# A change to a kernel

A Trainium2 kernel in raw Bass for eight cores. Each change is traced through the code before it is run; then its result is given, and at the end why.

## The inputs

From the reference program:

~~~python
kernel_name = 'mk_prb_d1_jaxref_1024_64761f'
def setup_inputs(seed: int = 0):
    np.random.seed(seed)
    _w = jnp.asarray
    def _L0_attn_setup():
        import jax, jax.numpy as jnp
        import numpy as np
        key = jax.random.key(seed)
        ks = jax.random.split(key, 5)
        B, T, D = (4, 4096, 1024)
        x = jax.random.normal(ks[0], (B, T, D), dtype=jnp.float32)
        Wqkv = jax.random.normal(ks[1], (D, 3 * D), dtype=jnp.float32) * D ** (-0.5)
        bqkv = jax.random.normal(ks[2], (3 * D,), dtype=jnp.float32) * 0.02
        Wout = jax.random.normal(ks[3], (D, D), dtype=jnp.float32) * D ** (-0.5)
        bout = jax.random.normal(ks[4], (D,), dtype=jnp.float32) * 0.02
        return {'x': x, 'Wqkv': Wqkv, 'bqkv': bqkv, 'Wout': Wout, 'bout': bout}
    _L0_attn_in = _L0_attn_setup()
    def _L0_ffn_setup():
        import jax, jax.numpy as jnp
        import numpy as np
        D_IN, D_HID = (1024, 4096)
        def _ternary(key, shape):
            return jax.random.randint(key, shape, -1, 2).astype(jnp.float32)
        def _tlin(x, w, s):
            return jnp.einsum('bsi,oi->bso', x, w) * s
        key = jax.random.key(seed)
        ks = jax.random.split(key, 12)
        inv = lambda fan: 1.0 / np.sqrt(fan).astype(np.float32)
        return {'x': jax.random.normal(ks[0], (4, 2048, D_IN), dtype=jnp.float32), 'w1_w': _ternary(ks[1], (D_HID, D_IN)), 'w1_s': jax.random.uniform(ks[2], (D_HID,), dtype=jnp.float32) * inv(D_IN), 'w2_w': _ternary(ks[3], (D_HID, D_IN)), 'w2_s': jax.random.uniform(ks[4], (D_HID,), dtype=jnp.float32) * inv(D_IN), 'h1_w': _ternary(ks[5], (D_HID, D_HID)), 'h1_s': jax.random.uniform(ks[6], (D_HID,), dtype=jnp.float32) * inv(D_HID), 'h2_w': _ternary(ks[7], (D_HID, D_HID)), 'h2_s': jax.random.uniform(ks[8], (D_HID,), dtype=jnp.float32) * inv(D_HID), 'w3_w': _ternary(ks[9], (D_IN, D_HID)), 'w3_s': jax.random.uniform(ks[10], (D_IN,), dtype=jnp.float32) * inv(D_HID)}
    _L0_ffn_in = _L0_ffn_setup()
    _d = {
        "L0_attn_x": _L0_attn_in["x"],
        "L0_attn_Wqkv": _L0_attn_in["Wqkv"],
        "L0_attn_bqkv": _L0_attn_in["bqkv"],
        "L0_attn_Wout": _L0_attn_in["Wout"],
        "L0_attn_bout": _L0_attn_in["bout"],
        "L0_ffn_w1_w": _L0_ffn_in["w1_w"],
        "L0_ffn_w1_s": _L0_ffn_in["w1_s"],
        "L0_ffn_w2_w": _L0_ffn_in["w2_w"],
        "L0_ffn_w2_s": _L0_ffn_in["w2_s"],
        "L0_ffn_h1_w": _L0_ffn_in["h1_w"],
        "L0_ffn_h1_s": _L0_ffn_in["h1_s"],
        "L0_ffn_h2_w": _L0_ffn_in["h2_w"],
        "L0_ffn_h2_s": _L0_ffn_in["h2_s"],
        "L0_ffn_w3_w": _L0_ffn_in["w3_w"],
        "L0_ffn_w3_s": _L0_ffn_in["w3_s"],
    }
    _x0 = _d["L0_attn_x"]
    _d["L0_attn_x"] = jax.random.normal(jax.random.fold_in(jax.random.key(seed), 1), (4, 4096, 1024), dtype=_x0.dtype)
    del _x0
    return _d
~~~

## The kernel

This version passes the check below. Parts that the changes do not touch are left out, as marked.

~~~python
import numpy as np
import ml_dtypes
import concourse.bass as bass
import concourse.mybir as mybir
from concourse.bass_utils import run_bass_kernel_spmd
from contextlib import ExitStack
F32 = mybir.dt.float32
BF16 = mybir.dt.bfloat16
F16 = mybir.dt.float16
AF = mybir.ActivationFunctionType
ALU = mybir.AluOpType
B, T, D, H = 4, 4096, 1024, 4096
NCORES = 8
TT = 1024
DC = D // 128
HC = H // 128
# ... lines 17 to 22 stand in the diff
OPERAND = [
    {1: 0, 2: 2, 3: 5, 4: 6, 5: 1, 6: 3, 7: 4},
    {1: 7, 2: 9, 3: 10, 4: 3, 5: 8, 6: 0, 7: 1},
# ... lines 26 to 29 left out
NR = 9
class Ring:
# ... lines 32 to 34 left out
    def add(self, key):
        self.at[key] = len(self.items)
        self.items.append(key)
def ring_order():
    ring = Ring()
    for i in range(4):
        for kind in ("k", "q", "v"):
# ... lines 42 to 44 left out
    for t in range(2):
        for u in range(16):
            ring.add(("w1", t, u))
            ring.add(("w2", t, u))
            if t == 0 and u >= WO_FROM:
                ring.add(("wo",) + divmod(u - WO_FROM, 4))
        for g in range(NG):
            for part in ("S1", "A11", "A21", "A22", "A12"):
                ring.add((part, t, g))
# ... lines 54 to 88 stand in the diff
    x_hbm = nc.dram_tensor("x_fm", [D, T], F32, kind="ExternalInput").ap()
    wqkv = nc.dram_tensor("wqkv_t", [12, 128, 2048], F32, kind="ExternalInput").ap()
    wout = nc.dram_tensor("wout_t", [4, 128, 2048], F32, kind="ExternalInput").ap()
    w1 = nc.dram_tensor("w1_t", [16, 128, 2048], F32, kind="ExternalInput").ap()
    w2 = nc.dram_tensor("w2_t", [16, 128, 2048], F32, kind="ExternalInput").ap()
# ... lines 94 to 96 left out
    consts = nc.dram_tensor("consts", [128, 168], F32, kind="ExternalInput").ap()
    ones_h = nc.dram_tensor("ones_bf", [128, 128], BF16, kind="ExternalInput").ap()
# ... lines 99 to 101 left out
    RING = ring_order()
    PLACE, BEFORE = psum_order()
    with ExitStack() as ctx:
        en = ctx.enter_context
        cst = en(nc.sbuf_tensor("cst", [128, 168], F32))
        ones_sb = en(nc.sbuf_tensor("ones_sb", [128, 128], BF16))
        kv_acc = en(nc.sbuf_tensor("kv_acc", [128, 8], F32))
        kvp = en(nc.sbuf_tensor("kvp", [128, 8], F32))
        blk = en(nc.sbuf_tensor("blk", [128, 11 * 8192], F16))
        ring = en(nc.sbuf_tensor("ring", [128, NR * 2048], F16))
        ta = en(nc.sbuf_tensor("ta", [128, 512], F32))
        tb = en(nc.sbuf_tensor("tb", [128, 512], F32))
        tu = en(nc.sbuf_tensor("tu", [128, 512], F32))
        ps = en(nc.psum_tensor("ps", [128, 4096], F32))
        BK, BV, BO, S1C, S2C, H1C, H2C, S3C = 8, 16, 24, 32, 64, 96, 128, 160
        def block(b, lo=0, n=8192):
            return blk[:, b * 8192 + lo:b * 8192 + lo + n]
        def chunk(b, c, n=1):
            return block(b, c * 512, n * 512)
        def f32_at(b, lo, n):
            return block(b, lo // 2, 2 * n).bitcast(F32)
# ... lines 123 to 128 stand in the diff
        rstd_b = f32_at(5, 8192, TT)
        rq_b = f32_at(5, 12288, TT)
        rstdn_b = f32_at(6, 0, TT)
        prod = f32_at(6, 4096, TT)
        qbuf = [block(7), block(8)]
        xn_buf = [block(9), block(10)]
        xo = [f32_at(10, j * 4096, TT) for j in range(4)]
        sil = [ta[:, :].bitcast(F16), tb[:, :].bitcast(F16)]
        pt = [f32_at(1, j * 2048, 512) for j in range(8)]
        ot = [f32_at(3, j * 2048, 512) for j in range(8)]
        quads = blk[:, :].rearrange("p (b c t) -> p b c t", b=11, c=16)
        def rows(buf, c, n=TT):
# ... lines 141 to 155 stand in the diff
        s_po = [sem(f"s_po{j}") for j in range(4)]
        s_save = sem("s_save")
# ... lines 158 to 186 stand in the diff
            t, g = divmod(G, NG)
            layer = 0 if g < 16 else 1 if g < 32 else 2
            return t, layer, g - LAYER_BASE[layer]
# ... lines 190 to 196 left out
            return t * 12 + layer * 4 + q + 1
        def taken(key):
            kind, i, n = key
# ... lines 200 to 210 stand in the diff
                return s_var, i + 1
            if kind == "w1":
                return s_sil, i * HC + n + 1
            if kind == "w2":
                return s_A, i * HC + n + 1
            return s_add, n + 1
# ... lines 217 to 223 stand in the diff
                return s_mm[kind], i * HC + 2 * n + 2
            if kind == "wo":
                return s_wo, i * DC + 2 * n + 2
# ... lines 227 to 230 left out
        count = [0] * NR
        for pos, (kind, _, _) in enumerate(RING.items):
# ... lines 233 to 235 left out
        def landed(eng, key):
            pos = RING.at[key]
            eng.wait_ge(s_w[pos % NR], fills[pos])
            return slot(pos)
        def weight_source(kind, i, n):
            if kind in ("k", "q", "v"):
                return wqkv[{"q": 0, "k": 4, "v": 8}[kind] + n, :, :]
            if kind in ("w1", "w2", "wo"):
                return {"w1": w1, "w2": w2, "wo": wout}[kind][n, :, :]
            quarter = ("A11", "A21", "A22", "A12").index(kind)
            layer, j = where(n)[1:]
            return (h1, h2, w3)[layer][j * 4 + quarter, :, :]
        def pool_program(po):
# ... lines 249 to 254 stand in the diff
                        po.wait_ge(s_S[2], ring_done(pos - NR)[1])
                po.dma_start(out=slot(pos), in_=weight_source(kind, i, n)).then_inc(s_w[pos % NR], 16)
        def out_rows(j, q):
            return j + (4 if q in (21, 22) else 0)
        Y = [(t, j, q) for t in range(2) for j in range(4) for q in (11, 22, 21, 12)]
        Y_AT = {key: n for n, key in enumerate(Y)}
        def y_place(t, j, q):
# ... lines 262 to 279 stand in the diff
                    sp.wait_ge(s_po[n % 4], 16 * (n // 4))
                sp.dma_start(out=xo[n % 4], in_=x_hbm[c * 128:(c + 1) * 128, t * TT:(t + 1) * TT]
# ... lines 282 to 284 left out
            for n in range(2 * DC):
                t, c = divmod(n, DC)
                sp.wait_ge(s_add, n + 1)
# ... lines 288 to 291 left out
            for j in range(4):
                sp.wait_ge(s_po[j], 64)
            def load_part(n):
                t, j, q = Y[n]
                r, col = y_place(t, j, q)
                sp.dma_start(out=pt[n % 8], in_=part_h[r, col]).then_inc(s_pt[n % 8], 16)
            for t in range(2):
                sp.wait_ge(s_P[7], group_of(t, 1, 15) + 1)
                if t == 0:
                    sp.wait_ge(s_P[2], group_of(0, 1, 15) + 1)
                    sp.dma_start(out=xn_buf[0], in_=xn1_h).then_inc(s_load, 16)
                for n in range(16 * t, 16 * t + 8):
                    load_part(n)
                for n in range(16 * t, 16 * t + 16):
                    _, j, q = Y[n]
                    r, col = y_place(t, j, q)
                    sp.wait_ge(s_y[q], t * 4 + j + 1)
                    sp.dma_start(out=out_h[r, col], in_=ot[n % 8]).then_inc(s_ot[n % 8], 16)
                    if n + 8 < 16 * t + 16:
                        load_part(n + 8)
            for j in range(8):
# ... lines 313 to 323 stand in the diff
                    pe.wait_ge(s_y[11], y_count(last))
# ... lines 325 to 373 stand in the diff
                    pe.wait_ge(s_load, 16)
                for u in range(16):
                    a = landed(pe, ("w1", t, u))
                    b = landed(pe, ("w2", t, u))
# ... lines 378 to 388 stand in the diff
                    if t == 0 and u >= WO_FROM:
                        attention_out(*divmod(u - WO_FROM, 4))
            def attention_out(s, u):
# ... lines 392 to 404 stand in the diff
            def product(k, G, w, first):
                t, layer, j = where(G)
                for kc in range(16):
                    if j == 0 and k in (1, 2, 3):
                        quad = {1: 11, 2: 21, 3: 22}[k]
                        if layer > 0:
                            pe.wait_ge(s_g[quad], t * 32 + LAYER_BASE[layer - 1] + kc + 1)
                        else:
                            pe.wait_ge(s_A, t * HC + 2 * kc + (1 if k == 1 else 2))
                    if j == 0 and k >= 4 and kc % 4 == 0:
                        pe.wait_ge(s_T[{4: 4, 5: 1, 6: 2, 7: 3}[k]], t_count(t, layer, kc // 4))
# ... lines 416 to 419 left out
            def finish(G):
                t, _, g = G // NG, 0, G % NG
# ... lines 422 to 426 left out
            def group(G):
# ... lines 428 to 450 left out
                product(2, G, landed(pe, ("A12", t, g)), False)
                pe.wait_ge(s_b, G + 1)
                pe.wait_ge(s_S[3], G + 1)
# ... lines 454 to 502 stand in the diff
                if t == 1:
                    ac.wait_ge(s_y[21], 4)
                    ac.wait_ge(s_y[12], 4)
                for n in range(HC):
                    v = t * HC + n
# ... lines 508 to 514 stand in the diff
                if layer == 2:
                    return
                n = j if q in (11, 12) else j + 16
                col = (H1C, H2C)[layer] + n
                ac.wait_ge(*after)
                if G == 0 and q == 22:
                    for r in range(4):
                        ac.wait_ge(s_po[r], 64)
                ac.activation(chunk(RESULT[layer][q], j), src, AF.Gelu,
                              scale=cst[:, col:col + 1]).then_inc(s_g[q], 1)
# ... lines 525 to 527 left out
            def group(G):
# ... lines 529 to 532 left out
                ac.wait_ge(s_P[1], G + 1)
                if g > 0:
                    if where(G - 1)[1] < 2:
                        ac.wait_ge(s_g[21], result_count(G - 1))
                    else:
                        ac.wait_ge(s_y[21], y_count(G - 1))
                else:
                    ac.wait_ge(s_A, (t + 1) * HC)
                ac.activation(ta[:, :], bank(1, G), AF.Identity).then_inc(s_a, 1)
# ... lines 542 to 598 stand in the diff
                ve.wait_ge(s_tp, j + 1)
                ve.scalar_tensor_tensor(prod, prod, 1.0, rstdn_b, ALU.mult, ALU.mult,
                                        accum_out=kvp[:, oc:oc + 1]).then_inc(s_tm, 1)
                ve.wait_ge(s_tm, j + 1)
                ve.tensor_add(kv_acc[:, oc:oc + 1], kv_acc[:, oc:oc + 1], kvp[:, oc:oc + 1]).then_inc(s_kv, 1)
            def scale_by_norm(s):
                ve.wait_ge(s_rq, s + 1)
                for oc in range(DC):
                    ve.tensor_mul(rows(qbuf[s], oc), rows(qbuf[s], oc), rq_b).then_inc(s_qs, 1)
            def scale_by_kv():
                ve.wait_ge(s_kv, 4 * DC)
                ve.wait_ge(s_qs, 2 * DC)
                for s in range(2):
                    for oc in range(DC):
                        ve.tensor_scalar(rows(qbuf[s], oc), rows(qbuf[s], oc), kv_acc[:, oc:oc + 1], None,
                                         ALU.mult).then_inc(s_qk, 1)
            def t_sum(n, t, layer, q):
                o = OPERAND[layer]
                count = t_count(t, layer, q)
                if n == 1:
                    out, a, b = o[5], o[5], o[1]
                elif n == 2:
                    ve.wait_ge(s_T[1], count)
                    out, a, b = o[6], o[3], o[5]
                elif n == 3:
                    ve.wait_ge(s_T[2], count)
                    out, a, b = o[7], o[6], o[1]
                else:
                    ve.wait_ge(s_T[2], count)
                    out, a, b = o[4], o[2], o[6]
                ve.tensor_tensor(chunk(out, 4 * q, 4), chunk(a, 4 * q, 4), chunk(b, 4 * q, 4),
                                 ALU.subtract).then_inc(s_T[n], 1)
            def gate(t):
# ... lines 632 to 644 stand in the diff
                    if t == 0 and upper and j < 8:
                        key_value(3, j)
# ... lines 647 to 658 left out
            def attention_out(first):
                for n in range(first, first + 2):
# ... lines 661 to 667 stand in the diff
                if layer < 2:
                    return
                n = Y_AT[(t, j, q)]
                col = S3C + out_rows(j, q)
                ve.wait_ge(*after)
# ... lines 673 to 675 left out
                ve.scalar_tensor_tensor(ot[n % 8], sum_ap, cst[:, col:col + 1], pt[n % 8],
                                        ALU.mult, ALU.add).then_inc(s_y[q], 1)
            def rest_22(G):
# ... lines 679 to 685 left out
                ve.tensor_tensor(tu[:, :], bank(7, G), ta[:, :], ALU.add).then_inc(s_u3, 1)
                ve.wait_ge(s_u3, G + 1)
                ve.tensor_tensor(tu[:, :], bank(5, G), tu[:, :], ALU.add).then_inc(s_c22, 1)
                output(G, 22, tu[:, :], (s_c22, G + 1))
            def rest_21_12(G):
                ve.wait_ge(s_P[4], G + 1)
                ve.tensor_tensor(ta[:, :], bank(4, G), ta[:, :], ALU.add).then_inc(s_c21, 1)
                output(G, 21, ta[:, :], (s_c21, G + 1))
                ve.wait_ge(s_P[3], G + 1)
                ve.tensor_tensor(tb[:, :], bank(3, G), tb[:, :], ALU.add).then_inc(s_c12, 1)
                output(G, 12, tb[:, :], (s_c12, G + 1))
            def group(G):
# ... lines 698 to 706 left out
                ve.tensor_tensor(s1, a21, a22, ALU.add).then_inc(s_S[1], 1)
# ... lines 708 to 712 left out
                ve.tensor_tensor(a11, s1, a11, ALU.subtract).then_inc(s_S[2], 1)
# ... lines 714 to 734 left out
                ve.tensor_tensor(tb[:, :], bank(6, G), ta[:, :], ALU.add).then_inc(s_b, 1)
# ... lines 736 to 743 left out
                ve.tensor_tensor(a12, a12, a11, ALU.subtract).then_inc(s_S[4], 1)
# ... lines 745 to 752 left out
                if g == NG - 1:
                    rest_22(G)
# ... lines 755 to 770 stand in the diff
                    group(t * NG + g)
        with nc.Block() as body:
# ... lines 773 to 778 left out
def _prep_shared(inp):
# ... lines 780 to 783 left out
    def halves(w):
        return w.reshape(2, 16, 128, -1).transpose(1, 0, 2, 3).reshape(w.shape)
# ... lines 786 to 801 left out
    consts = np.zeros((128, 168), np.float32)
# ... lines 803 to 834 left out
~~~

## The check

Each version is built for the chip and then run in the instruction-level simulator with its race detector on. The run must end, and the outputs must be finite and agree with the reference within bounds. A version can fail by a data race, a semaphore race, a deadlock, NaN or inf, wrong values, a read of memory that it has not written, or a refusal by the build. The simulator fills memory that was never written with NaN and refuses most reads of bytes that still belong to an earlier tile.

## Change 1, to the kernel above

~~~diff
--- before.py
+++ after.py
@@ -17,6 +17,9 @@
 EPS = 1e-5
 f32 = np.float32
 TILES = [2, 3, 0, 1]
+PIECES = [(0, 0, 512), (0, 512, 512), (1, 0, 1024), (2, 0, 1024), (3, 0, 1024)]
+QP = (3, 4)
+NORMS = [("k", 0), ("k", 1), ("k", 2), ("k", 3), ("q", 3), ("k", 4), ("q", 4)]
 LAYER_GROUPS = [16, 16, 4]
 LAYER_BASE = [0, 16, 32]
 NG = 36
@@ -54,35 +57,52 @@
     return ring
 def psum_order():
     place, before, last = {}, {}, {}
-    def use(key, p):
-        place[key] = p
-        before[key] = last.get(p)
-        last[p] = key
-    use(("sum", 0, 0), "B")
-    use(("ssq", 0, 0), "C")
-    for i in range(4):
+    def use(key, *banks):
+        place[key] = banks
+        before[key] = []
+        for b in banks:
+            if last.get(b) is not None and last[b] not in before[key]:
+                before[key].append(last[b])
+            last[b] = key
+    def pair(n):
+        return 2 * n, 2 * n + 1
+    def stats(p):
+        half = (p,) if p < 2 else (0, 1)
+        use(("sum", p, 0), *[2 + h for h in half])
+        use(("ssq", p, 0), *[4 + h for h in half])
+    stats(0)
+    for p, (_, lo, n) in enumerate(PIECES):
+        half = (p,) if p < 2 else (0, 1)
+        if p < 4 and p > 0:
+            stats(p + 1)
         for oc in range(DC):
-            use(("k", i, oc), "DC"[oc % 2])
-        use(("kn", i, 0), "A")
-        if i < 3:
-            use(("sum", i + 1, 0), "B")
-            use(("ssq", i + 1, 0), "C")
-        if i >= 2:
-            for oc in range(DC):
-                use(("q", i, oc), "DBC"[oc % 3])
-            use(("qn", i, 0), "A")
+            if p < 2:
+                use(("k", p, oc), (6, 7, 0, 1)[oc % 4])
+            else:
+                use(("k", p, oc), *pair((3, 0)[oc % 2]))
+            if p == 0 and oc == 3:
+                stats(1)
+        use(("kn", p, 0), *[4 + h for h in half])
         for oc in range(DC):
-            use(("v", i, oc), "DBCA"[oc % 4])
+            if p in QP:
+                use(("q", p, oc), *pair((3, 0, 1)[oc % 3]))
+        if p in QP:
+            use(("qn", p, 0), 2, 3)
+        for oc in range(DC):
+            if p < 2:
+                use(("v", p, oc), (6, 7, 0, 1)[oc % 4])
+            else:
+                use(("v", p, oc), *pair((3, 0, 2 if p in QP else 1)[oc % 3]))
     for t in range(2):
         for n in range(HC):
-            use(("w1", t, n), "BCDA"[(2 * n) % 4])
-            use(("w2", t, n), "BCDA"[(2 * n + 1) % 4])
+            use(("w1", t, n), *pair((1, 2, 3, 0)[(2 * n) % 4]))
+            use(("w2", t, n), *pair((1, 2, 3, 0)[(2 * n + 1) % 4]))
             if t == 0 and n % 2 and n // 2 >= WO_FROM:
                 m = n - 1 - 2 * WO_FROM
-                use(("wo", 0, m), "BCDA"[m % 4])
-                use(("wo", 0, m + 1), "BCDA"[(m + 1) % 4])
-        use(("st", t, 0), "A")
-        use(("st", t, 1), "B")
+                use(("wo", 0, m), *pair((1, 2, 3, 0)[m % 4]))
+                use(("wo", 0, m + 1), *pair((1, 2, 3, 0)[(m + 1) % 4]))
+        use(("st", t, 0), 0, 1)
+        use(("st", t, 1), 2, 3)
     return place, before
 def build_program():
     nc = bass.Bass("TRN2", target_bir_lowering=False, dynamic_dma_scratch_size=4096)
@@ -123,6 +143,10 @@
         xs = [blk[:, j * 2048:(j + 1) * 2048].bitcast(F32) for j in range(10)]
         xb = [block(2, 4096 + j * 1024, 1024).bitcast(BF16) for j in range(2)]
         sq = [block(2, 6144 + j * 1024, 1024).bitcast(BF16) for j in range(2)]
+        sq_odd = [block(6, 4096 + j * 1024, 1024).bitcast(BF16) for j in range(2)]
+        kp = [block(6, 6144 + j * 1024, 1024).bitcast(BF16) for j in range(2)]
+        kp += [ta[:, :].bitcast(BF16), tb[:, :].bitcast(BF16)]
+        kp_odd = tu[:, :].bitcast(BF16)
         kbuf, vbuf = block(3), block(4)
         tmp_f = f32_at(5, 0, TT)
         u_b = f32_at(5, 4096, TT)
@@ -141,15 +165,23 @@
             return buf[:, c * n:(c + 1) * n]
         def slot(pos, n=2048):
             return ring[:, (pos % NR) * 2048:(pos % NR) * 2048 + n]
-        def wide(p, h=None):
-            base = "ABCD".index(p) * 1024
-            return ps[:, base:base + 1024] if h is None else ps[:, base + h * 512:base + (h + 1) * 512]
+        def area(key):
+            banks = PLACE[key]
+            return ps[:, banks[0] * 512:(banks[-1] + 1) * 512]
+        def halves(key):
+            return [ps[:, b * 512:(b + 1) * 512] for b in PLACE[key]]
+        def seg(ap, p):
+            _, lo, n = PIECES[p]
+            return ap[:, lo:lo + n]
+        def steps(ap, p):
+            _, lo, n = PIECES[p]
+            return [ap[:, c:c + 512] for c in range(lo, lo + n, 512)]
         def bank(k, G):
             n = {1: 0, 2: 0, 6: 1, 7: 1, 4: 1}.get(k, 2 + G % 2)
             return ps[:, n * 512:(n + 1) * 512]
         def sem(name):
             return en(nc.semaphore(name))
-        s_ini = sem("s_ini")
+        s_ini, s_one = sem("s_ini"), sem("s_one")
         s_x = [sem(f"s_x{j}") for j in range(10)]
         s_w = [sem(f"s_w{j}") for j in range(NR)]
         s_xo = [sem(f"s_xo{j}") for j in range(4)]
@@ -158,29 +190,40 @@
         s_load = sem("s_load")
         s_pt = [sem(f"s_pt{j}") for j in range(8)]
         s_ot = [sem(f"s_ot{j}") for j in range(8)]
-        s_sum, s_nrm, s_wo = sem("s_sum"), sem("s_nrm"), sem("s_wo")
+        s_sum, s_ssq, s_nrm, s_wo = sem("s_sum"), sem("s_ssq"), sem("s_nrm"), sem("s_wo")
         s_mm = {kind: sem("s_mm_" + kind) for kind in ("k", "q", "v", "w1", "w2")}
         s_P = {k: sem(f"s_P{k}") for k in range(1, 8)}
         s_take = {kind: sem("s_take_" + kind) for kind in ("k", "q", "v")}
-        s_sq, s_u2, s_ln, s_rstd = sem("s_sq"), sem("s_u2"), sem("s_ln"), sem("s_rstd")
+        s_sqx, s_sqk = sem("s_sqx"), sem("s_sqk")
+        s_u2, s_ln, s_rstd = sem("s_u2"), sem("s_ln"), sem("s_rstd")
         s_kln, s_rk, s_qln, s_rq = sem("s_kln"), sem("s_rk"), sem("s_qln"), sem("s_rq")
         s_sil, s_a = sem("s_sil"), sem("s_a")
         s_g = {q: sem(f"s_g{q}") for q in (11, 12, 21, 22)}
         s_set, s_xb, s_mean, s_var, s_ub = sem("s_set"), sem("s_xb"), sem("s_mean"), sem("s_var"), sem("s_ub")
+        s_sqp, s_kp = sem("s_sqp"), sem("s_kp")
         s_na, s_xn, s_tp, s_tm, s_kv = sem("s_na"), sem("s_xn"), sem("s_tp"), sem("s_tm"), sem("s_kv")
         s_qs, s_qk, s_A, s_add = sem("s_qs"), sem("s_qk"), sem("s_A"), sem("s_add")
         s_S = {n: sem(f"s_S{n}") for n in range(1, 5)}
         s_T = {n: sem(f"s_T{n}") for n in range(1, 5)}
         s_b, s_u3, s_c22, s_c21, s_c12 = sem("s_b"), sem("s_u3"), sem("s_c22"), sem("s_c21"), sem("s_c12")
         s_y = {q: sem(f"s_y{q}") for q in (11, 12, 21, 22)}
-        SQ = {}
-        for c in range(DC):
-            SQ[("x", 0, c)] = len(SQ)
-        for i in range(4):
-            for kind, j in (("k", i), ("x", i + 1), ("q", i)):
-                if (kind == "x" and j < 4) or (kind == "q" and i >= 2) or kind == "k":
-                    for c in range(DC):
-                        SQ[(kind, j, c)] = len(SQ)
+        X_FILL = {}
+        count = [0] * 10
+        for p in range(5):
+            for c in range(DC):
+                if p < 2:
+                    X_FILL[(p, c)] = c - c % 2, 16 * (p + 1)
+                    count[c] = 32 * (c % 2 == 0)
+                else:
+                    j = ((p - 1) * DC + c) % 10
+                    count[j] += 16
+                    X_FILL[(p, c)] = j, count[j]
+        def x_slot(p, c):
+            return xs[(PIECES[p][0] * DC + c) % 10]
+        def x_landed(eng, p, c):
+            j, value = X_FILL[(p, c)]
+            eng.wait_ge(s_x[j], value)
+            return seg(x_slot(p, c), p)
         def group_of(t, layer, j):
             return t * NG + LAYER_BASE[layer] + j
         def where(G):
@@ -200,11 +243,11 @@
             if kind in ("k", "v"):
                 return s_take[kind], i * DC + n + 1
             if kind == "q":
-                return s_take["q"], (i - 2) * DC + n + 1
+                return s_take["q"], (i - 3) * DC + n + 1
             if kind == "kn":
                 return s_kln, i + 1
             if kind == "qn":
-                return s_qln, i - 1
+                return s_qln, i - 2
             if kind == "sum":
                 return s_mean, i + 1
             if kind == "ssq":
@@ -217,7 +260,7 @@
         def ring_done(pos):
             kind, i, n = RING.items[pos]
             if kind in ("k", "v"):
-                return s_mm[kind], i * DC + 2 * n + 2
+                return s_mm[kind], (i + 1) * DC + 2 * n + 2
             if kind == "q":
                 return s_mm["q"], (i - 2) * DC + 2 * n + 2
             if kind in ("w1", "w2"):
@@ -249,6 +292,10 @@
             for pos, (kind, i, n) in enumerate(RING.items):
                 if kind == "S1":
                     continue
+                if pos == 0:
+                    po.wait_ge(s_x[2], 16)
+                if pos == 2:
+                    po.wait_ge(s_x[4], 32)
                 if pos >= NR:
                     po.wait_ge(*ring_done(pos - NR))
                     if RING.items[pos - NR][0] == "S1":
@@ -262,18 +309,29 @@
             r, col = out_rows(j, q), t * TT + (512 if q in (12, 22) else 0)
             return slice(r * 128, (r + 1) * 128), slice(col, col + 512)
         def sp_program(sp):
-            sp.dma_start(out=cst[:, :], in_=consts).then_inc(s_ini, 16)
-            sp.dma_start(out=ones_sb[:, :], in_=ones_h).then_inc(s_ini, 16)
-            for n in range(4 * DC):
-                i, c = divmod(n, DC)
-                if n >= 10:
-                    sp.wait_ge(s_xn, n - 9)
-                sp.dma_start(out=xs[n % 10], in_=x_hbm[c * 128:(c + 1) * 128, TILES[i] * TT:(TILES[i] + 1) * TT]
-                             ).then_inc(s_x[n % 10], 16)
-            sp.wait_ge(s_xn, 4 * DC)
+            sp.dma_start(out=ones_sb[:, :], in_=ones_h).then_inc(s_one, 16)
+            for p in range(2):
+                if p == 1:
+                    sp.dma_start(out=cst[:, :], in_=consts).then_inc(s_ini, 16)
+                    sp.wait_ge(s_x[4], 16)
+                t0 = TILES[0] * TT + p * 512
+                for c in range(0, DC, 2):
+                    sp.dma_start(out=blk[:, c * 2048:(c + 2) * 2048].bitcast(F32).rearrange("p (c t) -> p c t", c=2)
+                                 [:, :, p * 512:(p + 1) * 512],
+                                 in_=x_hbm[c * 128:(c + 2) * 128, t0:t0 + 512].rearrange("(c p) t -> p c t", c=2)
+                                 ).then_inc(s_x[c], 16)
+            for p in range(2, 5):
+                i = PIECES[p][0]
+                for c in range(DC):
+                    n = i * DC + c
+                    if n >= 10:
+                        sp.wait_ge(s_xn, n - 9 + DC)
+                    sp.dma_start(out=xs[n % 10], in_=x_hbm[c * 128:(c + 1) * 128, TILES[i] * TT:(TILES[i] + 1) * TT]
+                                 ).then_inc(s_x[n % 10], 16)
+            sp.wait_ge(s_xn, 5 * DC)
             sp.dma_start(out=xn1_h, in_=xn_buf[1]).then_inc(s_save, 16)
             sp.wait_ge(s_save, 16)
-            sp.wait_ge(s_mm["v"], 4 * DC)
+            sp.wait_ge(s_mm["v"], 5 * DC)
             def load_x(n):
                 t, c = divmod(n, DC)
                 if n >= 4:
@@ -313,11 +371,11 @@
                 sp.wait_ge(s_ot[j], 64)
         def pe_program(pe):
             def room(key):
-                if BEFORE[key] is not None:
-                    if BEFORE[key][0] == "st":
-                        products_taken(BEFORE[key])
+                for old in BEFORE[key]:
+                    if old[0] == "st":
+                        products_taken(old)
                     else:
-                        pe.wait_ge(*taken(BEFORE[key]))
+                        pe.wait_ge(*taken(old))
             def products_taken(key):
                 last = group_of(key[1], 2, 3)
                 if key[2] == 0:
@@ -325,49 +383,51 @@
                     pe.wait_ge(s_c21, last + 1)
                 else:
                     pe.wait_ge(s_c12, last + 1)
-            def norm_mm(p, key, first, last):
-                n = SQ[key]
-                pe.wait_ge(s_sq, n + 1)
-                for h in range(2):
-                    m = pe.matmul(wide(p, h), ones_sb[:, :], sq[n % 2][:, h * 512:(h + 1) * 512],
-                                  start=first, stop=last)
+            def stat_pair(p, j):
+                J = p * 4 + j
+                if j == 0:
+                    room(("sum", p, 0))
+                    room(("ssq", p, 0))
+                pe.wait_ge(s_xb, J + 1)
+                for out, src in zip(halves(("sum", p, 0)), steps(xb[J % 2], p)):
+                    m = pe.matmul(out, ones_sb[:, :], src, start=(j == 0), stop=(j == 3))
+                m.then_inc(s_sum, 1)
+                pe.wait_ge(s_sqp, J + 1)
+                for out, src in zip(halves(("ssq", p, 0)), steps(sq[J % 2], p)):
+                    m = pe.matmul(out, ones_sb[:, :], src, start=(j == 0), stop=(j == 3))
+                m.then_inc(s_ssq, 1)
+            def norm_pair(kind, p, j):
+                key = (kind + "n", p, 0)
+                if j == 0:
+                    room(key)
+                J = NORMS.index((kind, p)) * 4 + j
+                pe.wait_ge(s_kp, J + 1)
+                for out, src in zip(halves(key), steps(kp[j], p)):
+                    m = pe.matmul(out, ones_sb[:, :], src, start=(j == 0), stop=(j == 3))
                 m.then_inc(s_nrm, 1)
-            def stats(i):
-                room(("sum", i, 0))
-                room(("ssq", i, 0))
-                for c in range(DC + 2):
-                    if c >= 2:
-                        norm_mm("C", ("x", i, c - 2), c == 2, c == DC + 1)
-                    if c < DC:
-                        k = i * DC + c
-                        pe.wait_ge(s_xb, k + 1)
-                        for h in range(2):
-                            m = pe.matmul(wide("B", h), ones_sb[:, :], xb[k % 2][:, h * 512:(h + 1) * 512],
-                                          start=(c == 0), stop=(c == DC - 1))
-                        m.then_inc(s_sum, 1)
-            def proj(kind, i, normed):
-                xn = xn_buf[i % 2]
-                if normed:
-                    room((kind + "n", i, 0))
-                for u in range(4):
-                    w = landed(pe, (kind, i, u))
-                    for jo in range(2):
-                        oc = 2 * u + jo
-                        p = PLACE[(kind, i, oc)]
-                        room((kind, i, oc))
-                        for kc in range(DC):
-                            if oc == 0 and kind == "k":
-                                pe.wait_ge(s_xn, i * DC + kc + 1)
-                            for h in range(2):
-                                m = pe.matmul(wide(p, h), w[:, kc * 256 + jo * 128:kc * 256 + (jo + 1) * 128],
-                                              rows(xn, kc)[:, h * 512:(h + 1) * 512],
-                                              start=(kc == 0), stop=(kc == DC - 1))
-                        m.then_inc(s_mm[kind], 1)
-                        if normed and oc >= 2:
-                            norm_mm("A", (kind, i, oc - 2), oc == 2, False)
-                if normed:
-                    norm_mm("A", (kind, i, DC - 2), False, False)
-                    norm_mm("A", (kind, i, DC - 1), False, True)
+            def out_tile(kind, p, oc):
+                i = PIECES[p][0]
+                w = landed(pe, (kind, i, oc // 2))
+                room((kind, p, oc))
+                for kc in range(DC):
+                    if oc == 0 and kind == "k":
+                        pe.wait_ge(s_xn, p * DC + kc + 1)
+                    lo = kc * 256 + oc % 2 * 128
+                    for out, src in zip(halves((kind, p, oc)), steps(rows(xn_buf[i % 2], kc), p)):
+                        m = pe.matmul(out, w[:, lo:lo + 128], src, start=(kc == 0), stop=(kc == DC - 1))
+                m.then_inc(s_mm[kind], 1)
+            def first_tiles():
+                for oc in range(4):
+                    room(("k", 0, oc))
+                w = [landed(pe, ("k", 0, oc // 2)) for oc in range(4)]
+                for kc in range(DC):
+                    pe.wait_ge(s_xn, kc + 1)
+                    for oc in range(4):
+                        lo = kc * 256 + oc % 2 * 128
+                        m = pe.matmul(halves(("k", 0, oc))[0], w[oc][:, lo:lo + 128],
+                                      steps(rows(xn_buf[0], kc), 0)[0], start=(kc == 0), stop=(kc == DC - 1))
+                        if kc == DC - 1:
+                            m.then_inc(s_mm["k"], 1)
             def hidden1(t):
                 xn = xn_buf[0]
                 if t == 1:
@@ -378,11 +438,11 @@
                     for jo in range(2):
                         n = 2 * u + jo
                         for kind, w in (("w1", a), ("w2", b)):
-                            p = PLACE[(kind, t, n)]
+                            p = halves((kind, t, n))
                             room((kind, t, n))
                             for kc in range(DC):
                                 for h in range(2):
-                                    m = pe.matmul(wide(p, h), w[:, kc * 256 + jo * 128:kc * 256 + (jo + 1) * 128],
+                                    m = pe.matmul(p[h], w[:, kc * 256 + jo * 128:kc * 256 + (jo + 1) * 128],
                                                   rows(xn, kc)[:, h * 512:(h + 1) * 512],
                                                   start=(kc == 0), stop=(kc == DC - 1))
                             m.then_inc(s_mm[kind], 1)
@@ -392,13 +452,13 @@
                 w = landed(pe, ("wo", s, u))
                 for jo in range(2):
                     n = s * DC + 2 * u + jo
-                    p = PLACE[("wo", 0, n)]
+                    p = halves(("wo", 0, n))
                     room(("wo", 0, n))
                     for kc in range(DC):
                         if u == 0 and jo == 0:
                             pe.wait_ge(s_qk, s * DC + kc + 1)
                         for h in range(2):
-                            m = pe.matmul(wide(p, h), w[:, kc * 256 + jo * 128:kc * 256 + (jo + 1) * 128],
+                            m = pe.matmul(p[h], w[:, kc * 256 + jo * 128:kc * 256 + (jo + 1) * 128],
                                           rows(qbuf[s], kc)[:, h * 512:(h + 1) * 512],
                                           start=(kc == 0), stop=(kc == DC - 1))
                     m.then_inc(s_wo, 1)
@@ -454,49 +514,85 @@
                 product(7, G, slot(RING.at[("A21", t, g)]), False)
                 if g == NG - 1:
                     finish(G)
-            pe.wait_ge(s_ini, 32)
-            stats(0)
-            for i in range(4):
-                proj("k", i, True)
-                if i < 3:
-                    stats(i + 1)
-                if i >= 2:
-                    proj("q", i, True)
-                proj("v", i, False)
+            pe.wait_ge(s_one, 16)
+            for j in range(4):
+                stat_pair(0, j)
+            first_tiles()
+            stat_pair(1, 0)
+            stat_pair(1, 1)
+            for oc in range(4, DC):
+                out_tile("k", 0, oc)
+                if oc < 6:
+                    stat_pair(1, oc - 2)
+            for oc in range(DC):
+                out_tile("v", 0, oc)
+                if oc >= 4:
+                    norm_pair("k", 0, oc - 4)
+            for p in range(1, 5):
+                for oc in range(DC):
+                    out_tile("k", p, oc)
+                    if p < 4 and oc % 2:
+                        stat_pair(p + 1, oc // 2)
+                normed = "k"
+                if p in QP:
+                    for oc in range(DC):
+                        out_tile("q", p, oc)
+                        if oc < 4:
+                            norm_pair("k", p, oc)
+                    normed = "q"
+                for oc in range(DC):
+                    out_tile("v", p, oc)
+                    if oc < 4:
+                        norm_pair(normed, p, oc)
             for t in range(2):
                 hidden1(t)
                 for g in range(NG):
                     group(t * NG + g)
         def act_program(ac):
-            def square(key, src_ap, after):
-                n = SQ[key]
-                ac.wait_ge(*after)
-                if n >= 2:
-                    ac.wait_ge(s_nrm, n - 1)
-                ac.activation(sq[n % 2], src_ap, AF.Square).then_inc(s_sq, 1)
-            def stats(i):
-                for c in range(DC):
-                    k = i * DC + c
-                    square(("x", i, c), xb[k % 2], (s_xb, k + 1))
-                ac.wait_ge(s_mean, i + 1)
-                ac.activation(u_b, tmp_f, AF.Square).then_inc(s_u2, 1)
-                ac.wait_ge(s_var, i + 1)
-                ac.activation(rstd_b, rstd_b, AF.Ln, bias=f32(EPS)).then_inc(s_ln, 1)
-                ac.wait_ge(s_ln, i + 1)
-                ac.activation(rstd_b, rstd_b, AF.Exp, scale=f32(-0.5)).then_inc(s_rstd, 1)
-            def take(kind, i, dst, bias0):
-                for oc in range(DC):
-                    value = (i - 2 if kind == "q" else i) * DC + oc + 1
-                    if kind in ("k", "v") and i > 0:
-                        ac.wait_ge(s_tp, (i - 1) * DC + oc + 1)
-                    ac.wait_ge(s_mm[kind], value)
-                    ac.activation(rows(dst, oc), wide(PLACE[(kind, i, oc)]), AF.Identity,
-                                  bias=cst[:, bias0 + oc:bias0 + oc + 1]).then_inc(s_take[kind], 1)
-                    if kind != "v":
-                        square((kind, i, oc), rows(dst, oc), (s_take[kind], value))
-            def inverse_norm(key, dst, s_mid, s_out, value):
-                ac.wait_ge(s_nrm, SQ[key] + 1)
-                ac.activation(dst, wide("A"), AF.Ln).then_inc(s_mid, 1)
+            def square_x(p, c):
+                J = p * 4 + c // 2
+                src = x_landed(ac, p, c)
+                if c % 2 == 0 and J >= 2:
+                    ac.wait_ge(s_ssq, J - 1)
+                out = sq_odd[J % 2] if c % 2 else sq[J % 2]
+                ac.activation(seg(out, p), src, AF.Square).then_inc(s_sqx, 1)
+            def rstd(p):
+                mean, r, u = seg(tmp_f, p), seg(rstd_b, p), seg(u_b, p)
+                ac.wait_ge(s_mean, p + 1)
+                ac.activation(u, mean, AF.Square).then_inc(s_u2, 1)
+                ac.wait_ge(s_var, p + 1)
+                ac.activation(r, r, AF.Ln, bias=f32(EPS)).then_inc(s_ln, 1)
+                ac.wait_ge(s_ln, p + 1)
+                ac.activation(r, r, AF.Exp, scale=f32(-0.5)).then_inc(s_rstd, 1)
+            def take(kind, p, oc):
+                i = PIECES[p][0]
+                dst, bias0, value = {"k": (kbuf, BK, p * DC + oc + 1), "v": (vbuf, BV, p * DC + oc + 1),
+                                     "q": (qbuf[i - 2], 0, (p - 3) * DC + oc + 1)}[kind]
+                dst = seg(rows(dst, oc), p)
+                if kind != "q" and i > 0:
+                    ac.wait_ge(s_tp, (i - 1) * DC + oc + 1)
+                ac.wait_ge(s_mm[kind], value)
+                ac.activation(dst, area((kind, p, oc)), AF.Identity,
+                              bias=cst[:, bias0 + oc:bias0 + oc + 1]).then_inc(s_take[kind], 1)
+                if kind == "v":
+                    return
+                n, j = NORMS.index((kind, p)), oc // 2
+                if oc % 2 == 0 and n > 0:
+                    ac.wait_ge(s_nrm, n * 4 + j - 3)
+                if oc % 2 and n * 4 + j > 0:
+                    ac.wait_ge(s_kp, n * 4 + j)
+                ac.wait_ge(s_take[kind], value)
+                ac.activation(seg(kp_odd if oc % 2 else kp[j], p), dst, AF.Square).then_inc(s_sqk, 1)
+            def inverse_norm(kind, p):
+                dst, s_mid, s_out, value = {"k": (rstdn_b, s_kln, s_rk, p + 1),
+                                            "q": (rq_b, s_qln, s_rq, p - 2)}[kind]
+                dst = seg(dst, p)
+                if kind == "k" and p > 1:
+                    ac.wait_ge(s_kv, PIECES[p][0] * DC)
+                if kind == "q" and p > 3:
+                    ac.wait_ge(s_qs, DC)
+                ac.wait_ge(s_nrm, NORMS.index((kind, p)) * 4 + 4)
+                ac.activation(dst, area((kind + "n", p, 0)), AF.Ln).then_inc(s_mid, 1)
                 ac.wait_ge(s_mid, value)
                 ac.activation(dst, dst, AF.Exp, scale=f32(-0.5)).then_inc(s_out, 1)
             def gate(t):
@@ -508,7 +604,7 @@
                     ac.wait_ge(s_mm["w1"], v + 1)
                     if n > 1:
                         ac.wait_ge(s_A, v - 1)
-                    ac.activation(sil[n % 2], wide(PLACE[("w1", t, n)]), AF.Silu,
+                    ac.activation(sil[n % 2], area(("w1", t, n)), AF.Silu,
                                   scale=cst[:, S1C + n:S1C + n + 1]).then_inc(s_sil, 1)
             def results(G, q, src, after):
                 t, layer, j = where(G)
@@ -542,57 +638,84 @@
                 if g > 0:
                     results(G - 1, 12, tb[:, :], (s_c12, G))
                 results(G, 11, bank(1, G), (s_P[2], G + 1))
-            ac.wait_ge(s_ini, 32)
-            stats(0)
-            for i in range(4):
-                take("k", i, kbuf, BK)
-                if i > 0:
-                    ac.wait_ge(s_kv, i * DC)
-                inverse_norm(("k", i, DC - 1), rstdn_b, s_kln, s_rk, i + 1)
-                if i < 3:
-                    stats(i + 1)
-                if i >= 2:
-                    take("q", i, qbuf[i - 2], 0)
-                    if i == 3:
-                        ac.wait_ge(s_qs, DC)
-                    inverse_norm(("q", i, DC - 1), rq_b, s_qln, s_rq, i - 1)
-                take("v", i, vbuf, BV)
+            for c in range(DC):
+                square_x(0, c)
+            rstd(0)
+            for c in range(DC):
+                square_x(1, c)
+            ac.wait_ge(s_ini, 16)
+            for oc in range(DC):
+                if oc == 4:
+                    rstd(1)
+                take("k", 0, oc)
+            for oc in range(DC):
+                take("v", 0, oc)
+            inverse_norm("k", 0)
+            for p in range(1, 5):
+                for oc in range(DC):
+                    take("k", p, oc)
+                    if p < 4:
+                        square_x(p + 1, oc)
+                if p < 4:
+                    rstd(p + 1)
+                normed = "k"
+                if p in QP:
+                    for oc in range(DC):
+                        take("q", p, oc)
+                        if oc == 4:
+                            inverse_norm("k", p)
+                    normed = "q"
+                for oc in range(DC):
+                    take("v", p, oc)
+                    if oc == 4:
+                        inverse_norm(normed, p)
             for t in range(2):
                 gate(t)
                 for g in range(NG):
                     group(t * NG + g)
         def dve_program(ve):
-            def stats(i):
-                for c in range(DC):
-                    k = i * DC + c
-                    ve.wait_ge(s_x[k % 10], 16 * (k // 10 + 1))
-                    if k >= 2:
-                        ve.wait_ge(s_sum, k - 1)
-                        ve.wait_ge(s_sq, SQ[("x",) + divmod(k - 2, DC)] + 1)
-                    ve.tensor_copy(xb[k % 2], xs[k % 10]).then_inc(s_xb, 1)
-                ve.wait_ge(s_nrm, SQ[("x", i, DC - 1)] + 1)
-                if i:
-                    ve.wait_ge(s_xn, i * DC)
-                ve.tensor_scalar(tmp_f, wide("B"), float(1.0 / D), None, ALU.mult).then_inc(s_mean, 1)
-                ve.wait_ge(s_u2, i + 1)
-                ve.scalar_tensor_tensor(rstd_b, wide("C"), float(1.0 / D), u_b,
+            def stat_pair(p, j):
+                J = p * 4 + j
+                a = x_landed(ve, p, 2 * j)
+                b = x_landed(ve, p, 2 * j + 1)
+                if J >= 2:
+                    ve.wait_ge(s_sum, J - 1)
+                ve.tensor_tensor(seg(xb[J % 2], p), a, b, ALU.add).then_inc(s_xb, 1)
+                ve.wait_ge(s_sqx, p * DC + 2 * j + 2)
+                ve.tensor_tensor(seg(sq[J % 2], p), seg(sq[J % 2], p), seg(sq_odd[J % 2], p),
+                                 ALU.add).then_inc(s_sqp, 1)
+            def norm_pair(kind, p, j):
+                n = NORMS.index((kind, p))
+                ve.wait_ge(s_sqk, n * DC + 2 * j + 2)
+                ve.tensor_tensor(seg(kp[j], p), seg(kp[j], p), seg(kp_odd, p), ALU.add).then_inc(s_kp, 1)
+            def rstd(p):
+                mean, r, u = seg(tmp_f, p), seg(rstd_b, p), seg(u_b, p)
+                ve.wait_ge(s_sum, p * 4 + 4)
+                if p:
+                    ve.wait_ge(s_xn, p * DC)
+                ve.tensor_scalar(mean, area(("sum", p, 0)), float(1.0 / D), None, ALU.mult).then_inc(s_mean, 1)
+                ve.wait_ge(s_ssq, p * 4 + 4)
+                ve.wait_ge(s_u2, p + 1)
+                ve.scalar_tensor_tensor(r, area(("ssq", p, 0)), float(1.0 / D), u,
                                         ALU.mult, ALU.subtract).then_inc(s_var, 1)
-                ve.wait_ge(s_rstd, i + 1)
-                ve.tensor_mul(u_b, tmp_f, rstd_b).then_inc(s_ub, 1)
-                ve.wait_ge(s_ub, i + 1)
-                if i >= 2:
-                    ve.wait_ge(s_mm["v"], (i - 1) * DC)
-                for c in range(DC):
-                    k = i * DC + c
-                    ve.tensor_mul(xs[k % 10], xs[k % 10], rstd_b).then_inc(s_na, 1)
-                    ve.wait_ge(s_na, k + 1)
-                    ve.tensor_tensor(rows(xn_buf[i % 2], c), xs[k % 10], u_b, ALU.subtract).then_inc(s_xn, 1)
+                ve.wait_ge(s_rstd, p + 1)
+                ve.tensor_mul(u, mean, r).then_inc(s_ub, 1)
+                ve.wait_ge(s_ub, p + 1)
+                if p >= 3:
+                    ve.wait_ge(s_mm["v"], (p - 1) * DC)
+            def normalise(p, c):
+                k = p * DC + c
+                a = seg(x_slot(p, c), p)
+                ve.tensor_mul(a, a, seg(rstd_b, p)).then_inc(s_na, 1)
+                ve.wait_ge(s_na, k + 1)
+                ve.tensor_tensor(seg(rows(xn_buf[PIECES[p][0] % 2], c), p), a, seg(u_b, p),
+                                 ALU.subtract).then_inc(s_xn, 1)
             def key_value(i, oc):
                 j = i * DC + oc
                 if oc == 0:
-                    ve.wait_ge(s_rk, i + 1)
-                ve.wait_ge(s_take["k"], j + 1)
-                ve.wait_ge(s_take["v"], j + 1)
+                    ve.wait_ge(s_rk, i + 2)
+                ve.wait_ge(s_take["k"], j + 1 + DC)
+                ve.wait_ge(s_take["v"], j + 1 + DC)
                 if j:
                     ve.wait_ge(s_tm, j)
                 ve.tensor_mul(prod, rows(kbuf, oc), rows(vbuf, oc)).then_inc(s_tp, 1)
@@ -632,13 +755,12 @@
                 for n in range(HC):
                     v = t * HC + n
                     j, upper = divmod(n, 2)
-                    p = PLACE[("w2", t, n)]
                     ve.wait_ge(s_mm["w2"], v + 1)
                     ve.wait_ge(s_sil, v + 1)
                     o = OPERAND[0]
                     two = (o[2], o[3]) if upper else (o[1], o[5])
                     ve.scalar_tensor_tensor(quads[:, two[0]:two[1] + 1:two[1] - two[0], j, :],
-                                            wide(p).rearrange("p (h t) -> p h t", h=2),
+                                            area(("w2", t, n)).rearrange("p (h t) -> p h t", h=2),
                                             cst[:, S2C + n:S2C + n + 1],
                                             sil[n % 2].rearrange("p (h t) -> p h t", h=2),
                                             ALU.mult, ALU.mult).then_inc(s_A, 1)
@@ -661,7 +783,7 @@
                     ve.wait_ge(s_wo, n + 1)
                     ve.wait_ge(s_xo[n % 4], 16 * (n // 4 + 1))
                     c = n % DC
-                    ve.scalar_tensor_tensor(xo[n % 4], wide(PLACE[("wo", 0, n)]), cst[:, BO + c:BO + c + 1],
+                    ve.scalar_tensor_tensor(xo[n % 4], area(("wo", 0, n)), cst[:, BO + c:BO + c + 1],
                                             xo[n % 4], ALU.add, ALU.add).then_inc(s_add, 1)
             def output(G, q, sum_ap, after):
                 t, layer, j = where(G)
@@ -755,16 +877,36 @@
                     rest_21_12(G)
             ve.memset(kv_acc[:, :], 0.0).then_inc(s_set, 1)
             ve.wait_ge(s_set, 1)
-            ve.wait_ge(s_ini, 32)
-            stats(0)
-            for i in range(4):
-                if i < 3:
-                    stats(i + 1)
-                if i >= 2:
-                    scale_by_norm(i - 2)
-                if i < 3:
-                    for oc in range(DC):
-                        key_value(i, oc)
+            for j in range(4):
+                stat_pair(0, j)
+            rstd(0)
+            for c in range(DC):
+                normalise(0, c)
+                if c % 2:
+                    stat_pair(1, c // 2)
+            rstd(1)
+            for c in range(DC):
+                normalise(1, c)
+                if c % 2:
+                    norm_pair("k", 0, c // 2)
+            for p in range(1, 5):
+                for oc in range(DC):
+                    if p > 1:
+                        key_value(p - 2, oc)
+                    if oc % 2:
+                        if p < 4:
+                            stat_pair(p + 1, oc // 2)
+                        norm_pair("k", p, oc // 2)
+                if p < 4:
+                    rstd(p + 1)
+                for c in range(DC):
+                    if p < 4:
+                        normalise(p + 1, c)
+                    if p in QP and c % 2:
+                        norm_pair("q", p, c // 2)
+                if p in QP:
+                    scale_by_norm(p - 3)
+            ve.wait_ge(s_ini, 16)
             for t in range(2):
                 gate(t)
                 for g in range(NG):
~~~

### Trace

1. The diff in order.
 - Constants: `PIECES` (tile 0 split into two 512-column pieces), `QP`, `NORMS`.
 - `psum_order`: places become tuples of 512-column banks, and `before` becomes a list.
 - Buffers: `sq_odd`, four `kp` and `kp_odd`, in block 6 and in ta/tb/tu.
 - Helpers: `area`, `halves`, `seg` and `steps` replace `wide`.
 - Semaphores: s_one, s_ssq, s_sqx, s_sqk, s_sqp and s_kp are new. s_sq goes.
 - `X_FILL` and `x_landed` give the x-load values. `taken` and `ring_done` are re-indexed.
 - Pool: two new waits on s_x.
 - SP: x loads for pieces 0 and 1 as two-chunk DMAs.
 - PE: `stat_pair`, `norm_pair`, `out_tile`, `first_tiles`, new main order.
 - ACT and DVE: work per piece, in a new order.
 - Gate and attention code: only the naming of PSUM places changes.

2. Do the new buffers overlap others? `xs` takes halves 0 to 20479, so block 2 up to 4096. In block 6, `rstdn_b` is 0–2047, `prod` 2048–4095, `sq_odd` 4096–6143 and `kp[0:2]` 6144–8191. ta, tb and tu hold 512 fp32, which is 1024 bf16 each. Disjoint from one another and from `xs`, `rstdn_b` and `prod`.

3. PSUM places for the first pieces: sum 0 bank 2, ssq 0 bank 4, k tiles in 6, 7, 0, 1, sum 1 bank 3, ssq 1 bank 5, kn 0 bank 4 after ssq 0. For piece 2, sum uses 2, 3 and ssq 4, 5, waiting on kn 0 and ssq 1. kn 1 on bank 5 follows ssq 2, whose `s_var` 3 comes from DVE `rstd(2)`, placed ahead of what PE needs it for. For p=3, v on pair 2 follows kn 3, taken at s_kln 4. `room` walks each list, so banks are guarded.

4. x slot counts. Pieces 0 and 1 give s_x[0], [2], [4], [6] the values 16 then 32. For p=2, slots 8 and 9 reach 16 and slot 0 reaches 48. The SP reuse at n=10 waits `s_xn` ≥ 9, the normalise of piece 1, chunk 0. This agrees with `X_FILL`.

5. Can the wait for s_x[6] ≥ 16 be met by the wrong DMA? SP issues four piece-0 loads, then `sp.wait_ge(s_x[4], 16)`, then the four piece-1 loads on the same semaphores. SP does not wait for s_x[6] to reach 16 before the second load on it is issued. The Trainium skill's DMA page says completion is not FIFO per issuing engine, and that two DMAs in flight on one semaphore can fill each other's count. So `x_landed(ac, 0, 6)` at 16 could be met by a mix. A possible semaphore race; whether the detector reports it depends on how it orders one queue's DMAs.

6. Startup order on PE: `stat_pair(0, j)` for j 0..3, then `first_tiles()`, then `stat_pair(1, 0)` and `stat_pair(1, 1)`. Each `stat_pair` raises `s_sum` once. After the four of piece 0, s_sum = 4 and s_ssq = 4.

7. `first_tiles` waits `pe.wait_ge(s_xn, kc + 1)` for kc 0..7, so it leaves its loop only after s_xn has reached 8. Its weights come through Pool, which waits s_x[2] ≥ 16 and s_x[4] ≥ 32. SP reaches both without help from PE or DVE, so the weights arrive.

8. DVE over the same stretch. `stat_pair(0, 0..3)`: J=0..3, with waits on s_sum of 1 at J=2 and 2 at J=3, both reached. `rstd(0)` waits s_sum 4 and s_ssq 4, then s_u2 and s_rstd from ACT. ACT has run the eight `square_x(0, c)` and goes into `rstd(0)`, so these arrive.

9. Next on DVE: `for c in range(DC): normalise(0, c); if c % 2: stat_pair(1, c // 2)`.
 - c=0, 1: s_xn = 2. `stat_pair(1, 0)` has J=4 and waits s_sum ≥ 3, met. It needs s_sqx ≥ 10, from ACT `square_x(1, 0)` and `(1, 1)`, which wait s_ssq ≥ 3, met.
 - c=2, 3: s_xn = 4. `stat_pair(1, 1)` has J=5 and waits s_sum ≥ 4, met. ACT's J=5 wait is s_ssq ≥ 4, met.
 - c=4, 5: s_xn = 6. `stat_pair(1, 2)` has J=6 and waits `s_sum` ≥ J − 1 = 5.

10. Who raises s_sum to 5? Only PE's `stat_pair(1, 0)`, placed after `first_tiles()`. At that moment PE is in `first_tiles` at kc=6, waiting s_xn ≥ 7. s_xn 7 comes only from `normalise(0, 6)`, which DVE issues after `stat_pair(1, 2)`. DVE waits for PE and PE waits for DVE.

11. Could another instruction break the cycle? `s_sum` is incremented in one place, `m.then_inc(s_sum, 1)` in PE `stat_pair`. `s_xn` is incremented in one place, DVE `normalise`. Both engines issue their programs in order, and the waits stand in the streams themselves. ACT is also held at `square_x(1, 4)`, J=6, waiting s_ssq ≥ 5 from the same PE call. The cycle does not depend on timing.

12. Later places, briefly. The sharing of `kp[j]` between k and q waits s_nrm = 4n + j − 3, which for q of piece 3 (n=4) is 13 + j, the k pair j just consumed by PE. The ring value `(i + 1) * DC + 2n + 2` fits tile 0 being used by both of its pieces. `key_value` uses s_rk `i + 2` and takes offset by 8, again consistent. None of these is reached.

13. Weighing: step 5 is a race that depends on DMA landing order and on how strictly the detector reads it. Steps 9 to 11 stop the kernel on every schedule, with PE waiting for s_xn 7 and DVE for s_sum 5. The forecast is a hang during the first tile, with a semaphore-race report on s_x as the alternative.

Verdict before the run: it deadlocks (chance of passing: 3 in 100).

### Result

The version failed with a semaphore race.

~~~text
SemaphoreRace: Activation (I-17093) waits for semaphore $108 s_x6 >= 16, which can be met by SP (I-50) (incremented it to 16) and also by SP (I-56) (incremented it to 32): on hardware the wait may pass after either.
~~~

## Trying a fix

Step 5 found this race: SP's I-50 takes s_x6 to 16, I-56 to 32, while `sp.wait_ge(s_x[4], 16)` leaves s_x[6] unwaited. SP must wait for every first load's 16. Steps 9 to 11's cycle also needs PE's `stat_pair(1, 0)` ahead of `first_tiles()`.

~~~diff
--- before.py
+++ after.py
@@ -314,5 +314,6 @@
                 if p == 1:
                     sp.dma_start(out=cst[:, :], in_=consts).then_inc(s_ini, 16)
-                    sp.wait_ge(s_x[4], 16)
+                    for c in range(0, DC, 2):
+                        sp.wait_ge(s_x[c], 16)
                 t0 = TILES[0] * TT + p * 512
                 for c in range(0, DC, 2):
@@ -518,6 +519,6 @@
             for j in range(4):
                 stat_pair(0, j)
+            stat_pair(1, 0)
             first_tiles()
-            stat_pair(1, 0)
             stat_pair(1, 1)
             for oc in range(4, DC):
@@ -646,5 +647,5 @@
             ac.wait_ge(s_ini, 16)
             for oc in range(DC):
-                if oc == 4:
+                if oc == 3:
                     rstd(1)
                 take("k", 0, oc)
~~~

Each increment to 32 now follows the counted 16. Early `stat_pair(1, 0)` supplies s_sum 5; banks 3 and 5 are free. A second cycle is cut too: ACT's `take("k", 0, 3)` waits s_kp 1, which DVE raises only after `rstd(1)` gets s_u2 2 from ACT. With `rstd(1)` at oc 3, three takes are issued, enough for PE's tiles 4 and 5. Later counts recount cleanly; another hidden fault remains the risk. Chance of passing: 84 in 100.

The patched version passed the check.

The run confirms that the three edits together pass the check; the patched version was not run on a chip. No edit was tested alone, so the two cycles remain readings of the code. The race is cured by the new wait on s_x[6]: all piece-0 loads land before any piece-1 load is issued. For "every first load's 16", the message shows the need on s_x[6] only.

## Why change 1 failed

The rule is the Trainium skill's, from its DMA page: two DMAs in flight on one semaphore can fill each other's count. That page measured stale data from this, so a chip can be harmed: ACT, and DVE through the same `x_landed`, could read columns of piece 0 that have not landed. Before the change each slot took one load per use, and its reload waited `sp.wait_ge(s_xn, n - 9)`, after the readers.

The trace in hindsight. Step 13 went wrong. Step 5 had the semaphores and the wait, then left the race open as dependent on how the detector "orders one queue's DMAs", and step 13 ranked it behind the hang. It was assumed that a hang certain on every schedule is met first. The printed code shows that the second s_x[6] load needs only s_x[4] >= 16, without PE or DVE, while a hang appears only once nothing can move.

Steps 6 to 11 hold on a recount. No result shows their cycle, as the first check reported the race and the patched version already moves `stat_pair(1, 0)`.

The trace passed over a second cycle. `take("k", 0, 3)` on ACT waits s_kp >= 1, which DVE raises after its `rstd(1)`. That waits s_u2 >= 2, which ACT raises only at oc 4. Step 12 checked the `kp[j]` count and not the one for `kp_odd`. The patched version calls ACT's `rstd(1)` at oc 3.

To carry over. When loads are split so that one semaphore gets two DMAs, check for each one that the second load is ordered after the first load's full count, or after every wait that counts only the first. A wait on the issuing engine can do this directly or through a chain of waits. Rank such a race at the start of a run ahead of a hang, which shows only once the run has stalled. After finding one cycle, go on tracing as if it were cut, since it can hide another.
